# A change to a kernel

A Trainium2 kernel in raw Bass. Each change is traced through the code before it is run; then its result is given, and at the end why.

## The inputs

From the reference program:

~~~python
kernel_name = 'mk_cond_seq_d2_seqx_r2_78c132'
~~~

The reference program's inputs, by name, type and shape:

~~~text
x: float32 [4, 1024, 512]
cond_1024: float32 [4, 512]
L0_cond_ada_w: float32 [512, 3072]
L0_cond_ada_b: float32 [3072]
L0_cond_ssm_w1: float32 [512, 512]
L0_cond_ssm_b1: float32 [512]
L0_cond_ssm_w2: float32 [512, 512]
L0_cond_ssm_b2: float32 [512]
L0_cond_ff_w1: float32 [512, 1024]
L0_cond_ff_b1: float32 [1024]
L0_cond_ff_w2: float32 [1024, 512]
L0_cond_ff_b2: float32 [512]
L1_cond_ln_g: float32 [512]
L1_cond_ln_b: float32 [512]
L1_cond_Wg: float32 [512, 512]
L1_cond_bg: float32 [512]
L1_cond_Wb: float32 [512, 512]
L1_cond_bb: float32 [512]
L1_cond_Wqkv: float32 [1536, 512]
L1_cond_bqkv: float32 [1536]
L1_cond_Wp: float32 [512, 512]
L1_cond_bp: float32 [512]
L1_cond_W1: float32 [2048, 512]
L1_cond_b1: float32 [2048]
L1_cond_W2: float32 [512, 2048]
L1_cond_b2: float32 [512]
~~~

## The kernel

This version passes the check below. Parts that the changes do not touch are left out, as marked.

~~~python
from contextlib import ExitStack
import concourse.bass as bass
from concourse import mybir
P = 128
B, N, D = 4, 1024, 512
T = B * N
FF = 2 * D
H, HD = 16, 32
KT = D // P
FT = FF // P
CH = 512
NCH = T // CH
TT = CH // P
G = B * KT
HG = P // HD
KC = N // P
QH = N // CH
RING = 3
# ... lines 19 to 34 left out
HI, LO = 0, 1
TERMS = ((HI, HI), (HI, LO), (LO, HI))
# ... lines 37 to 40 left out
def split_product(pe, out, stationary, moving, start, stop):
    for n, (a, b) in enumerate(TERMS):
        last = pe.matmul(out, stationary(a), moving(b), start=start and n == 0, stop=stop and n == len(TERMS) - 1)
    return last
# ... lines 45 to 48 left out
def early(nc, *specs):
    with ExitStack() as ctx:
        return [ctx.enter_context(nc.sbuf_tensor(*spec)) for spec in specs]
def load_stack(eng, sh, qs, ks, g, slot):
    for row, part in enumerate((HI, LO, HI)):
        src = sh.qk_d[1, part, g].rearrange("(j d) n -> d j n", d=HD)
        eng.dma_start(ks[HD * row:HD * (row + 1), slot].bitcast(F32), src).then_inc(sh.stack_loaded[slot], 16)
    for half in range(QH):
        for row, part in enumerate((HI, HI, LO)):
            src = sh.qk_d[0, part, g, :, half * CH:(half + 1) * CH].rearrange("(j d) n -> d j n", d=HD)
            eng.dma_start(qs[HD * row:HD * (row + 1), slot, half].bitcast(F32), src).then_inc(sh.stack_loaded[slot], 16)
def load_attended(eng, sh, s):
    for k in range(KT):
        eng.dma_start(sh.projection_a[s % A_RING][:, k].bitcast(F32),
                      sh.at_d[KT * (s // QH) + k, s % QH]).then_inc(sh.a_loaded[s % A_RING], 16)
def load_residual(eng, sh, s):
    eng.dma_start(sh.projection_x[s % A_RING], sh.x2_d[s * CH:(s + 1) * CH].rearrange("(t p) d -> p t d", p=P)).then_inc(sh.x_loaded[s % A_RING], 16)
def load_style(eng, sh, b):
    for i in range(2):
        eng.dma_start(sh.style[:, b % 2, i], sh.rows_d[2 + i, b].partition_broadcast(P)).then_inc(sh.st_loaded[b % 2], 16)
def project_chunk(pe, sh, s):
    a = sh.projection_a[s % A_RING]
    pe.wait_ge(sh.a_loaded[s % A_RING], 16 * KT * (s // A_RING + 1))
    for t in range(TT):
        acc = sh.ps[4 * (s % 2) + t]
        if s >= 2:
            pe.wait_ge(sh.h1_ready, TT * (s - 2) + t + 1)
        add_bias(pe, sh, acc[:])
        for k in range(KT):
            ins = split_product(pe, acc[:], lambda part: a[:, k, part, t * P:(t + 1) * P], lambda part: sh.wp[:, part, k, :], False, k == KT - 1)
        ins.then_inc(sh.p_done, 1)
def split_in_place(eng, sh, n):
    return eng.tensor_tensor(sh.w0[:, LO, n, :], sh.w0_raw[:, LO, n, :], sh.w0[:, HI, n, :].bitcast(F32), ALU.subtract)
def raw_weight(sh, weights, n):
    return sh.w0_raw[:, LO, n, :].rearrange("p (k n) -> p k n", n=weights[n].shape[-1])
def setup_stage(nc, sh, x_in, cond_t, ada_w, wg_t, wb_t, row_bias, lngb, colpack, neg_mask, ident_in, weights):
    with ExitStack() as ctx:
        def sb(name, shape, dt=F32):
            return ctx.enter_context(nc.sbuf_tensor(name, shape, dt))
        def sem(name):
            return ctx.enter_context(nc.semaphore(name))
        SLOTS = 4
# ... lines 91 to 121 left out
        ps = sh.ps
# ... lines 123 to 136 left out
        def _(act):
# ... lines 138 to 140 left out
            act.dma_start(sh.cols[:], colpack).then_inc(consts_loaded, 16)
# ... lines 142 to 144 left out
            act.dma_start(sh.ident[:], ident_in).then_inc(consts_loaded, 16)
# ... lines 146 to 148 left out
            for n in range(2):
                act.wait_ge(raw_loaded[n], 16)
                nc.scalar.copy(sh.w0[:, HI, n, :], sh.w0_raw[:, LO, n, :]).then_inc(w_hi, 1)
        @block.tensor
        def _(pe):
            def turn_rows():
# ... lines 155 to 157 left out
                for i, row in enumerate(TURNED):
                    for k in range(KT):
                        at = (i * KT + k) * B
                        last = pe.transpose(ps[0][:, at:at + B], rows[:, row, k * P:(k + 1) * P], sh.ident[0:B, 0:B])
                last.then_inc(turned_ready, 1)
            pe.wait_ge(cond_loaded, 16)
            for n, row in enumerate(ROW_ORDER):
# ... lines 165 to 170 left out
                for k in range(KT):
                    last = pe.matmul(ps[n][0:B, :], act_t[:, k, :], mod_w[:, n % SLOTS, k, :], start=k == 0, stop=k == KT - 1)
                last.then_inc(row_ps_ready, 1)
        @block.vector
        def _(dve):
# ... lines 176 to 179 left out
            nc.vector.scalar_tensor_tensor(sh.bias_rows[:], br_hi[:].bitcast(F32), mask2[:, 0:1], br_raw[:], ALU.mult, ALU.add)
# ... lines 181 to 187 left out
            for t in range(TT):
                nc.vector.tensor_scalar(sh.xn1[:, t, :], sh.xa[:, t, :], mv[:, t, 0:1], rstd[:, t:t + 1],
                                        ALU.subtract, ALU.mult).then_inc(xn_ready, 1)
            for n, row in enumerate(ROW_ORDER):
# ... lines 192 to 197 left out
                nc.vector.scalar_tensor_tensor(rows[:, row, :], ps[n][0:B, :], one, rows[:, row, :], ALU.add, ALU.add).then_inc(rows_ready, 1)
                if row in (GATE_MSA, GATE_MLP):
                    bias = BIAS_MSA if row == GATE_MSA else BIAS_MLP
                    dve.wait_ge(rows_ready, n + 1)
                    nc.vector.tensor_tensor(rows[:, bias, :], rows[:, bias, :], rows[:, row, :], ALU.mult).then_inc(bias_gated, 1)
                if n == 1:
                    dve.wait_ge(rows_ready, 2)
                    nc.vector.tensor_tensor(rows[:, SLN_S, :], rows[:, GAMMA, :], lngb4[:, 0, :], ALU.mult).then_inc(gb_step, 1)
                    nc.vector.tensor_tensor(rows[:, SLN_T, :], rows[:, GAMMA, :], lngb4[:, 1, :], ALU.mult).then_inc(gb_step, 1)
                    dve.wait_ge(gb_step, 2)
                    nc.vector.tensor_tensor(rows[:, SLN_T, :], rows[:, SLN_T, :], rows[:, BETA, :], ALU.add).then_inc(gb_step, 1)
            dve.wait_ge(turned_ready, 1)
            nc.vector.tensor_copy(sh.mod[:].rearrange("p a k b -> p (a k b)"), ps[0][:, 0:len(TURNED) * KT * B]).then_inc(mod_ready, 1)
        @block.gpsimd
        def _(pool):
# ... lines 213 to 217 left out
            nc.gpsimd.tensor_tensor(ve[:], mv[:, :, 1], sh.eps[:, 0], ALU.add).then_inc(ve_ready, 1)
# ... lines 219 to 221 left out
            for row in SPREAD_ORDER:
                if row in ROW_ORDER:
                    pool.wait_ge(rows_ready, ROW_ORDER.index(row) + 1)
                elif row in (BIAS_MSA, BIAS_MLP):
# ... lines 226 to 231 left out
def l0_stage(nc, sh, x_in, weights, wqkv):
    with ExitStack() as ctx:
        def sb(name, shape, dt=F32):
            return ctx.enter_context(nc.sbuf_tensor(name, shape, dt))
        def sem(name):
            return ctx.enter_context(nc.semaphore(name))
# ... lines 238 to 255 left out
        turned = [sem("l0_t1_done"), sem("l0_t2_done")]
# ... lines 257 to 277 left out
        ps = sh.ps
# ... lines 279 to 295 left out
        def _(sp):
# ... lines 297 to 311 left out
            def store(s, slot):
                if isinstance(s, int) and s == NCH - 1:
                    for t in range(TT):
                        sp.wait_ge(x2_ready, TT * s + t + 1)
                        sp.dma_start(x2_v[s][:, t], x1[:, slot, t]).then_inc(x1_free, 16)
                    return
                sp.wait_ge(x2_ready, TT * (s + 1))
                sp.dma_start(x2_v[s], x1[:, slot]).then_inc(x1_free, 16)
# ... lines 320 to 342 left out
        def _(pe):
            def turn(which, s, half):
                for t in range(TT):
# ... lines 346 to 349 left out
                    for k in range(KT):
                        last = pe.transpose(half[k][:, t * P:(t + 1) * P], xn[which][:, t, k * P:(k + 1) * P], sh.ident[:])
                    last.then_inc(turned[which], 1)
            def to_features(w, src, n_in, ms, half, done):
                for n, m in enumerate(ms):
                    for k in range(n_in):
                        last = split_product(pe, half[n][:], lambda a: w[a][:, k, m * P:(m + 1) * P],
                                             lambda a: src[:, a, k, :], k == 0, k == n_in - 1)
                    last.then_inc(done, 1)
            def to_tokens(w, src, n_in, half, ready_from, done, between=None):
                def add(t, k):
# ... lines 361 to 370 left out
                for t in range(TT):
                    add(t, n_in - 2)
                    add(t, n_in - 1).then_inc(done, 1)
            def second_ff(s, half, at=U_F1, between=None):
                pe.wait_ge(gt_full, uses(s, at) + TT)
# ... lines 376 to 422 left out
        def _(act):
# ... lines 424 to 438 left out
            def step(s, parity, b, b_next, last):
                lo, hi = banks(parity, 0), banks(parity, 1)
                gelu(ACT.Gelu, l1_done, s, U_L1, range(KT), C_B1, lo)
                if isinstance(s, int) and s == 0:
                    for n in range(2, 6):
                        act.wait_ge(ff_loaded[n - 2], 16)
                        nc.scalar.copy(sh.w0[:, HI, n, :], sh.w0_raw[:, LO, n, :]).then_inc(ff_hi, 1)
# ... lines 446 to 456 left out
            for c in range(3):
                act.wait_ge(qkv_loaded[c], 16)
                nc.scalar.copy(sh.w0[:, HI, c, :], sh.w0_raw[:, LO, c, :]).then_inc(qkv_hi, 1)
        @block.vector
        def _(dve):
            def hi_parts(u0, n, dst):
                for i in range(n):
                    dve.wait_ge(gt_full, u0 + i + 1)
                    nc.vector.tensor_copy(dst[:, HI, i, :], gt[:, i % 2, :]).then_inc(gt_hi, 1)
# ... lines 466 to 472 left out
            def ln_apply(which, s, src, dst=None):
                dst = xn[which] if dst is None else dst
                dve.wait_ge(rstd_ready[which], s + which)
                for t in range(TT):
                    if which == 1 and not (isinstance(s, int) and s == 0):
                        dve.wait_ge(turned[which], TT * (s - 1) + t + 1)
                    nc.vector.tensor_scalar(dst[:, t, :], src[:, t, :], mv[:, which, t, 0:1], rstd[:, which, t:t + 1],
                                            ALU.subtract, ALU.mult).then_inc(xn_ready[which], 1)
            def residual(which, s, half, src, dst, done, ready):
                for t in range(TT):
                    dve.wait_ge(done, TT * s + t + 1)
                    dve.wait_ge(biased[which], TT * s + t + 1)
                    nc.vector.tensor_tensor(half[t][:], half[t][:], gate[:, which, :], ALU.mult).then_inc(gated[which], 1)
                    dve.wait_ge(gated[which], TT * s + t + 1)
                    nc.vector.tensor_tensor(dst[:, t, :], half[t][:], src[:, t, :], ALU.add).then_inc(ready, 1)
# ... lines 488 to 530 left out
        def _(pool):
            def lo_parts(u0, n, dst):
                for i in range(n):
                    pool.wait_ge(gt_hi, u0 + i + 1)
                    nc.gpsimd.tensor_tensor(dst[:, LO, i, :], gt[:, i % 2, :], dst[:, HI, i, :].bitcast(F32),
                                            ALU.subtract).then_inc(gt_lo, 1)
            def inv_std(which, s, eps=0):
                s = s - (1 - which)
                pool.wait_ge(mv_ready[which], TT * (s + 1))
                nc.gpsimd.tensor_tensor(ve[:, which, :], mv[:, which, :, 1], sh.eps[:, eps], ALU.add).then_inc(ve_ready[which], 1)
                pool.wait_ge(ve_ready[which], s + 1)
                nc.gpsimd.tensor_tensor(rstd[:, which, :], ve[:, which, :], sh.minus_half[:], ALU.pow).then_inc(rstd_ready[which], 1)
            def add_gated_bias(which, s, b, tokens):
# ... lines 544 to 548 left out
                for t in range(TT):
                    nc.gpsimd.tensor_tensor(tokens[:, t, :], tokens[:, t, :], gated_bias[:, which, :], ALU.add).then_inc(biased[which], 1)
# ... lines 551 to 553 left out
            def step(s, parity, b, b_prev, last):
                first = isinstance(s, int) and s == 0
# ... lines 556 to 578 left out
def qkv_stage(nc, sh):
    with ExitStack() as ctx:
        def sb(name, shape, dt=F32):
            return ctx.enter_context(nc.sbuf_tensor(name, shape, dt))
        def sem(name):
            return ctx.enter_context(nc.semaphore(name))
# ... lines 585 to 601 left out
        turned = sem("qk_turned")
# ... lines 603 to 609 left out
        ps = sh.ps
# ... lines 611 to 613 left out
        def _(sp):
# ... lines 615 to 633 left out
            sp.wait_ge(sh.stack_loaded[RING - 1], 16 * STACK_LOADS)
        @block.tensor
        def _(pe):
            def turn(s, lo=0):
                if lo is not None:
                    pe.wait_ge(qk_lo, lo)
                for t in range(TT):
                    pe.wait_ge(xn_ready, TT * s + t + 1)
                    for k in range(KT):
                        last = pe.transpose(ps[k][:, t * P:(t + 1) * P], xn[:, t, k * P:(k + 1) * P], sh.ident[:])
                    last.then_inc(turned, 1)
            def step(s, parity, last):
                first = isinstance(s, int) and s == 0
                if first:
                    pe.wait_ge(gt_full, KT)
                for k in range(KT if first else 0):
                    pe.wait_ge(gt_hi, k + 1)
                    pe.wait_ge(gt_lo, k + 1)
                    for m in range(KT):
                        ins = split_product(pe, ps[m][:], lambda a: w[:, a, 0, k, m * P:(m + 1) * P],
# ... lines 654 to 658 left out
                for m in range(KT if first else 0, NM):
                    if m >= KT and not (isinstance(s, int) and s == 0):
                        pe.wait_ge(v_ready, TT * (s - 1) + m - KT + 1)
                    for k in range(KT):
                        ins = split_product(pe, ps[m][:], lambda a: w[:, a, m // KT, k, (m % KT) * P:(m % KT + 1) * P],
                                            lambda a: nt[:, parity, a, k, :], k == 0, k == KT - 1)
                    ins.then_inc(qk_done, 1)
                if not last:
                    turn(s + 1, NM * s + KT)
                for t in range(TT):
                    pe.wait_ge(qk_lo, NM * s + KT + t + 1)
                    out = ps[KT + t]
# ... lines 671 to 681 left out
        def _(act):
            def styled(s, b):
                for k in range(KT):
                    waits = [(turned, TT * (s + 1))]
                    if not (isinstance(s, int) and s == 0):
                        waits += [(gt_hi, KT * (s - 1) + k + 1), (gt_lo, KT * (s - 1) + k + 1)]
                    wait_apart(act, sh.act_passed, waits)
                    nc.scalar.activation(gt[:, k, :], ps[k][:], ACT.Identity,
                                         bias=sh.mod[:, 5, k, bass.ds(b, 1)],
                                         scale=sh.mod[:, 4, k, bass.ds(b, 1)]).then_inc(gt_full, 1)
            def step(s, b, b_next, half):
                for m in range(NM):
                    act.wait_ge(qk_done, NM * s + m + 1)
                    act.wait_ge(qk_free, 16 * NM * (s + 1))
                    nc.scalar.activation(qk[:, m, HI, :], ps[m][:], ACT.Identity,
                                         bias=sh.cols[:, C_BQ + m:C_BQ + m + 1]).then_inc(qk_hi, 1)
                if b_next is not None:
                    styled(s + 1, b_next)
                def store(t):
                    act.wait_ge(v_ready, TT * s + t + 1)
                    dst = sh.v_d[bass.ds(KT * b, KT), :, half * TT + t, :]
                    act.dma_start(dst.rearrange("g p f -> p g f"),
                                  v[:, t, :].rearrange("p (g f) -> p g f", g=KT)).then_inc(v_free, 16)
                for t in range(TT):
                    store(t)
# ... lines 707 to 715 left out
        def _(dve):
            def norm(s, slot, loads):
# ... lines 718 to 724 left out
                for t in range(TT):
                    dve.wait_ge(turned, TT * (s - 1) + t + 1)
                    nc.vector.tensor_scalar(xn[:, t, :], x[slot][:, t, :], mv[:, t, 0:1], rstd[:, t:t + 1],
                                            ALU.subtract, ALU.mult).then_inc(xn_ready, 1)
            def hi_parts(s, parity):
                for k in range(KT):
                    dve.wait_ge(gt_full, KT * s + k + 1)
                    nc.vector.tensor_copy(nt[:, parity, HI, k, :], gt[:, k, :]).then_inc(gt_hi, 1)
            def step(s, parity, loads):
                if loads is not None:
                    norm(s + 1, 1 - parity, loads)
                for m in range(NM):
                    dve.wait_ge(qk_hi, NM * s + m + 1)
                    nc.vector.scalar_tensor_tensor(qk[:, m, LO, :], ps[m][:], sh.cols[:, C_BQ + m:C_BQ + m + 1],
                                                   qk[:, m, HI, :].bitcast(F32), ALU.add, ALU.subtract).then_inc(qk_lo, 1)
                if loads is not None:
                    hi_parts(s + 1, 1 - parity)
                if isinstance(s, int) and s == 0:
                    dve.wait_ge(bv_loaded, 16)
                dve.wait_ge(v_free, 16 * TT * (s + 1))
                for t in range(TT):
                    dve.wait_ge(v_done, TT * s + t + 1)
                    nc.vector.tensor_tensor(v[:, t, :], ps[KT + t][:], bv[:], ALU.add).then_inc(v_ready, 1)
# ... lines 748 to 755 left out
            nc.vector.memset(sh.early_ks[96:98, RING - 1].bitcast(F32), 1.0)
# ... lines 757 to 761 left out
        def _(pool):
            def inv_std(s):
                pool.wait_ge(mv_ready, TT * s)
                nc.gpsimd.tensor_tensor(ve[:], mv[:, :, 1], sh.eps[:, 1], ALU.add).then_inc(ve_ready, 1)
                pool.wait_ge(ve_ready, s)
                nc.gpsimd.tensor_tensor(rstd[:], ve[:], sh.minus_half[:], ALU.pow).then_inc(rstd_ready, 1)
            def lo_parts(s, parity):
                for k in range(KT):
                    pool.wait_ge(gt_hi, KT * s + k + 1)
                    nc.gpsimd.tensor_tensor(nt[:, parity, LO, k, :], gt[:, k, :],
                                            nt[:, parity, HI, k, :].bitcast(F32), ALU.subtract).then_inc(gt_lo, 1)
# ... lines 773 to 778 left out
                inv_std(2 * b + 1)
                lo_parts(2 * b + 1, 1)
def attention_stage(nc, sh, wp_t):
    with ExitStack() as ctx:
        def sb(name, shape, dt=F32):
            return ctx.enter_context(nc.sbuf_tensor(name, shape, dt))
        def sem(name):
            return ctx.enter_context(nc.semaphore(name))
# ... lines 787 to 798 stand in the diff
        sh.projection_a = [a01[:, 0], a01[:, 1], a23[:, 0], a23[:, 1]]
        sh.projection_x = [x01[:, 0], x01[:, 1], x23[:, 0], x23[:, 1]]
        sb("at_stacks_place", [P, 2 * RING * HG * N])
        qs, ks = sh.early_qs, sh.early_ks
        v = sb("at_v", [P, RING, KC, P])
        probs = sb("at_probs", [P, 4, HG, CH])
        psum2 = sb("at_pair", [P, 2, HG, CH])
        av_sb = sb("at_av_sb", [P, QH, CH])
        den_sb = sb("at_den_sb", [P, QH, CH])
        rden = sb("at_rden", [P, QH, CH])
        den_c = sb("at_den_c", [P, QH, DW])
        rden_c = sb("at_rden_c", [P, QH, DW])
        prod = sb("at_prod", [P, QH, CH])
        out = sb("at_out", [P, QH, 2, CH], F32R)
        mrow = sb("at_mrow", [P, QH, UNITS])
        neg_t = sb("at_neg_t", [UNITS, 2, P])
        ones_col = sb("at_ones_col", [P, HD])
        wp_raw = psum2[:, 0]
        stack_loaded = sh.stack_loaded
        negm_loaded = sem("at_negm_loaded")
        ones_ready, ones_col_ready = sem("at_ones_ready"), sem("at_ones_col_ready")
        et_done, exp_done = sem("at_et_done"), sem("at_exp_done")
        e_done, max_done = sem("at_e_done"), sem("at_max_done")
        mrow_clear = sem("at_mrow_clear")
# ... lines 823 to 829 stand in the diff
        rden_loaded = [sem(f"at_rden_loaded{i}") for i in range(QH)]
        last_hi = sem("at_last_hi")
# ... lines 832 to 840 stand in the diff
            return QH * g + h + 1
        def groups(eng, group):
            group(0, 2, nth=0, first=True)
            with eng.Fori(0, 4) as k:
                for i in range(RING):
                    group(3 * k + i + 1, i, nth=k + (i + 2) // RING)
            group(13, 0, nth=4)
            group(14, 1, nth=5, load=False)
            group(15, 2, load=False, with_next=False)
        def units_of_step(g, slot, i, with_next):
            if i >= SWITCH and not with_next:
                return []
            whose, at = (g + 1, (slot + 1) % RING) if i >= SWITCH else (g, slot)
            n = 2 * ((i - SWITCH) % STEPS)
            return [(whose, at, (n + a) // UNITS, (n + a) % UNITS, QH * UNITS * whose + n + a) for a in range(2)]
        FIRST_UNITS = 2 * LEAD
        block = ctx.enter_context(nc.Block())
        @block.sync
        def _(sp):
            def load_group(g, slot):
                load_stack(sp, sh, qs, ks, g, slot)
                load_v(g, slot)
            def load_v(g, slot):
                sp.dma_start(v[:, slot], sh.v_d[g]).then_inc(stack_loaded[slot], 16)
            def place_neg(g, slot, half):
                sp.wait_ge(negt_taken, halves(g, half))
                for part in range(2):
# ... lines 868 to 874 stand in the diff
                sp.sem_inc(sh.sp_passed, 1)
                sp.dma_start(den_c[:, half],
                             den_sb[0:P:HD, half].rearrange("j (r c) -> j r c", c=DW)).then_inc(den_spread[half], 16)
            def widen_rden(g, half):
                first = isinstance(g, int) and g == 0
                sp.wait_ge(rden_ready, halves(g, half))
                if not first:
                    sp.sem_inc(sh.sp_passed, 1)
                    sp.wait_ge(rden_loaded[half], 16 * HG * g)
# ... lines 884 to 886 left out
                if not first:
                    sp.sem_inc(sh.sp_passed, 1)
                    sp.wait_ge(out_hi, halves(g, half) - 2)
                sp.sem_inc(sh.sp_passed, 1)
                for j in range(HG):
                    sp.dma_start(rden[HD * j:HD * (j + 1), half],
                                 sh.rden_d[half, j].partition_broadcast(HD)).then_inc(rden_loaded[half], 16)
            def store(g, half):
                sp.wait_ge(out_ready, halves(g, half))
                sp.dma_start(sh.at_d[g, half], out[:, half].bitcast(F32)).then_inc(out_free[half], 16)
            def group(g, slot, nth=None, first=False, load=True, with_next=True):
                if not with_next:
                    sp.wait_ge(av_done, STEPS * g)
                    for half in range(QH):
                        sp.wait_ge(out_free[half], 16 * (KT + 1))
                    for half in range(QH):
                        load_attended(sp, sh, half)
                        load_residual(sp, sh, half)
                    for b in range(2):
                        load_style(sp, sh, b)
                if not first and load:
# ... lines 908 to 923 stand in the diff
            load_group(2, 1)
            groups(sp, group)
            for half in range(QH):
                store(G - 1, half)
            for half in range(QH):
                sp.wait_ge(sh.a_loaded[half], 16 * KT)
                sp.wait_ge(sh.x_loaded[half], 16)
                sp.wait_ge(sh.st_loaded[half], 32)
        @block.tensor
        def _(pe):
            def max_unit(unit, keys):
                g, slot, half, u, n = unit
                j, c = u // TT, u % TT
                if keys == 0 and not (isinstance(n, int) and n < 2):
# ... lines 938 to 952 stand in the diff
                pe.wait_ge(exp_done, HG * (STEPS * g + i + 1))
                if kc == 0 and not (isinstance(g, int) and g == 0 and i == 0):
                    pe.wait_ge(av_taken, QH * g + i // KC)
                for j in range(HG):
                    rows = slice(HD * j, HD * (j + 1))
# ... lines 958 to 989 stand in the diff
                    if with_next and i == SWITCH:
# ... lines 991 to 1016 stand in the diff
                    turn_max(0, 0)
                for keys in range(2):
                    max_unit((0, RING - 1, n // UNITS, n % UNITS, n), keys)
            pe.wait_ge(ones_ready, 1)
# ... lines 1021 to 1032 stand in the diff
            project_chunk(pe, sh, 0)
        @block.scalar
        def _(act):
            def take_av(g, half):
                act.wait_ge(av_done, STEPS * g + KC * (half + 1))
# ... lines 1038 to 1048 stand in the diff
                        act.wait_ge(av_done, STEPS * g + i - 3)
# ... lines 1050 to 1070 stand in the diff
                dve.wait_ge(e_done, 2 * (n + 1))
                nc.vector.tensor_reduce(mrow[:, half, u:u + 1], e_ps[u % 2], AX.XY, ALU.max).then_inc(max_done, 1)
            def negate_max(g, half):
# ... lines 1074 to 1082 stand in the diff
                    dve.wait_ge(rden_stored[half], 16 * g)
                nc.vector.reciprocal(rden_c[:, half], den_c[:, half]).then_inc(rden_ready, 1)
            def group(g, slot, nth=None, first=False, load=True, with_next=True):
                for i in range(STEPS):
                    units = units_of_step(g, slot, i, with_next)
                    for unit in units[0:1]:
                        take_max(*unit)
                    if i == TURN[1]:
                        negate_max(g, 1)
                    if with_next and i == TURN[0]:
# ... lines 1093 to 1101 stand in the diff
            nc.vector.memset(neg_t[:], 0.0).then_inc(mrow_clear, 1)
            dve.wait_ge(mrow_clear, 2)
            dve.sem_inc(out_free[0], 16)
            dve.sem_inc(out_free[1], 16)
            for n in range(FIRST_UNITS):
                take_max(0, RING - 1, n // UNITS, n % UNITS, n)
# ... lines 1108 to 1114 stand in the diff
            dve.wait_ge(av_taken, halves(G - 1, 1))
            dve.wait_ge(out_ready, halves(G - 1, 1) - 2)
            dve.wait_ge(out_free[1], 16 * G)
            nc.vector.tensor_tensor(out[:, 1, HI], av_sb[:, 1], rden[:, 1], ALU.mult).then_inc(last_hi, 1)
            nc.vector.tensor_tensor(prod[:, 1], av_sb[:, 1], rden[:, 1], ALU.mult).then_inc(last_hi, 1)
            dve.wait_ge(last_hi, 2)
            dve.wait_ge(out_ready, halves(G - 1, 0))
            nc.vector.tensor_tensor(out[:, 1, LO], prod[:, 1], out[:, 1, HI].bitcast(F32), ALU.subtract).then_inc(out_ready, 1)
        @block.gpsimd
        def _(pool):
            def multiply(g, half):
                pool.wait_ge(av_taken, halves(g, half))
                pool.wait_ge(rden_loaded[half], 16 * HG * (g + 1))
                nc.gpsimd.tensor_tensor(prod[:, half], av_sb[:, half], rden[:, half], ALU.mult).then_inc(prod_ready, 1)
            def round_off(g, half):
                pool.wait_ge(out_free[half], 16 * (g + 1))
                nc.gpsimd.tensor_tensor(out[:, half, HI], av_sb[:, half], rden[:, half], ALU.mult).then_inc(out_hi, 1)
            def remain(g, half):
                pool.wait_ge(prod_ready, halves(g, half))
                pool.wait_ge(out_hi, halves(g, half))
# ... lines 1135 to 1140 stand in the diff
                        if pair == 1:
                            remain(g - 1, 0)
                        if pair == 3:
                            multiply(g - 1, 1)
                        if pair == 4:
                            round_off(g - 1, 1)
                        if pair == 5:
# ... lines 1148 to 1158 stand in the diff
            nc.gpsimd.tensor_tensor(sh.wp[:, LO], wp_raw[:], sh.wp[:, HI].bitcast(F32), ALU.subtract).then_inc(wp_lo, 1)
            pool.wait_ge(wp_lo, 1)
            groups(pool, group)
            multiply(G - 1, 0)
            round_off(G - 1, 0)
            remain(G - 1, 0)
PROJECTION_TILES = (("o_x01", [P, 2, TT, D], F32), ("o_a23", [P, 2, KT, 2, CH], F32R), ("o_a01", [P, 2, KT, 2, CH], F32R),
                    ("o_x23", [P, 2, TT, D], F32), ("o_style", [P, 2, 2, D], F32))
PROJECTION_WORDS = 2 * 2 * TT * D + 2 * 2 * KT * 2 * CH + 2 * 2 * D
def out_stage(nc, sh, y_out):
    with ExitStack() as ctx:
        def sb(name, shape, dt=F32):
            return ctx.enter_context(nc.sbuf_tensor(name, shape, dt))
        def sem(name):
            return ctx.enter_context(nc.semaphore(name))
# ... lines 1174 to 1191 left out
        def _(sp):
            def load_chunk(s):
                if s >= A_RING:
                    sp.wait_ge(p_done, TT * (s - A_RING + 1))
                if s == LAST - 1:
                    for half in range(QH):
                        sp.wait_ge(sh.out_free[half], 16 * (G + 1))
# ... lines 1199 to 1202 left out
            def store(s):
                sp.wait_ge(y_ready, TT * (s + 1))
                sp.dma_start(y_v[s], z[:, s % 2]).then_inc(z_free[s % 2], 16)
            for s in range(2, A_RING):
                load_chunk(s)
            for s in range(LAST):
                if s + A_RING < NCH:
                    load_chunk(s + A_RING)
                if s >= 1:
                    store(s - 1)
                if s % 2 == 0 and 2 <= s < NCH - 2:
                    load_style(sp, sh, s // 2 + 1)
            store(LAST - 1)
# ... lines 1216 to 1221 left out
        def _(pe):
            for s in range(1, NCH):
                project_chunk(pe, sh, s)
        @block.vector
        def _(dve):
            def add_residual(s, t):
                dve.wait_ge(p_done, TT * s + t + 1)
                nc.vector.tensor_tensor(h1[:, s % 2, t, :], sh.ps[4 * (s % 2) + t][:], sh.projection_x[s % A_RING][:, t, :], ALU.add).then_inc(h1_ready, 1)
# ... lines 1230 to 1234 left out
            def centre(s, t):
                dve.wait_ge(mv_ready, TT * s + t + 1)
                nc.vector.scalar_tensor_tensor(z[:, s % 2, t, :], h1[:, s % 2, t, :], mv[:, s % 2, t, 0:1],
                                               sh.style[:, s // 2 % 2, 0], ALU.subtract, ALU.mult).then_inc(centred, 1)
            def finish(s, t):
                dve.wait_ge(centred, TT * s + t + 1)
                dve.wait_ge(h1t_ready, TT * s + t + 1)
                nc.vector.scalar_tensor_tensor(z[:, s % 2, t, :], z[:, s % 2, t, :], rstd[:, s % 2, t:t + 1], h1t[:, t, :],
                                               ALU.mult, ALU.add).then_inc(y_ready, 1)
# ... lines 1244 to 1267 left out
        def _(pool):
            def inv_std(s):
                pool.wait_ge(mv_ready, TT * (s + 1))
                nc.gpsimd.tensor_tensor(ve[:], mv[:, s % 2, :, 1], sh.eps[:, 1], ALU.add).then_inc(ve_ready, 1)
                pool.wait_ge(ve_ready, s + 1)
                nc.gpsimd.tensor_tensor(rstd[:, s % 2], ve[:], sh.minus_half[:], ALU.pow).then_inc(rstd_ready, 1)
            def add_shift(s, t, after):
# ... lines 1275 to 1277 left out
                nc.gpsimd.tensor_tensor(h1t[:, t, :], h1[:, s % 2, t, :], sh.style[:, s // 2 % 2, 1], ALU.add).then_inc(h1t_ready, 1)
# ... lines 1279 to 1287 left out
def build(nc, x, cond_t, ada_w, wg_t, wb_t, row_bias, lngb, colpack, biasrows, neg_mask, ident, w1, w2, fw1, fw2, wqkv, wp_t, y,
          stages=5):
    with ExitStack() as ctx:
        sh = Shared()
        def sb(name, shape, dt=F32):
            return ctx.enter_context(nc.sbuf_tensor(name, shape, dt))
        sh.psum = ctx.enter_context(nc.psum_tensor("banks", [P, 8, CH], F32))
        sh.ps = [sh.psum[:, i] for i in range(8)]
        sh.ident = sb("ident_sb", [P, P])
        sh.cols = sb("cols", [P, NCOL])
        sh.mod = sb("mod", [P, len(TURNED), KT, B])
        sh.ones2 = sb("ones2", [2, P], F32R)
        sh.bias_rows = sb("bias_rows", [2, D], F32R)
        sh.minus_half = sb("minus_half", [P, TT])
        sh.eps = sb("eps", [P, 2, TT])
        sh.act_passed, sh.dve_passed, sh.pe_passed, sh.sp_passed = (ctx.enter_context(nc.semaphore(f"{e}_passed")) for e in ("act", "dve", "pe", "sp"))
        sh.biasrows_in = biasrows
        sh.rows_d = nc.dram_tensor("rows_scratch", [len(SPREAD), B, D], F32, kind="Internal").ap()
        sh.x2_d = nc.dram_tensor("x2_scratch", [T, D], F32, kind="Internal").ap()
        sh.qk_d = nc.dram_tensor("qk_scratch", [2, 2, G, P, N], F32, kind="Internal").ap()
        sh.v_d = nc.dram_tensor("v_scratch", [G, P, KC, P], F32, kind="Internal").ap()
        sh.rden_d = nc.dram_tensor("rden_scratch", [QH, HG, CH], F32, kind="Internal").ap()
        sh.at_d = nc.dram_tensor("attn_scratch", [G, QH, P, 2, CH], F32, kind="Internal").ap()
# ... lines 1311 to 1313 left out
        sh.stack_loaded = [ctx.enter_context(nc.semaphore(f"stack_loaded{i}")) for i in range(RING)]
        sh.a_loaded, sh.x_loaded, sh.st_loaded = ([ctx.enter_context(nc.semaphore(f"o_{n}_loaded{i}")) for i in range(size)]
                                                  for n, size in (("a", A_RING), ("x", A_RING), ("st", 2)))
        sh.out_free = [ctx.enter_context(nc.semaphore(f"at_out_free{i}")) for i in range(QH)]
        sh.p_done, sh.h1_ready = (ctx.enter_context(nc.semaphore("o_" + n)) for n in ("p_done", "h1_ready"))
        sh.early_qs, sh.early_ks = early(nc, ("early_qs", [P, RING, QH, HG, CH], F32R), ("early_ks", [P, RING, HG, N], F32R))
# ... lines 1320 to 1334 left out
        sh.wp = ctx.enter_context(nc.sbuf_tensor("wp", [P, 2, KT, D], F32R, side="right"))
# ... lines 1336 to 1339 left out
def layout(i):
# ... lines 1341 to 1343 left out
    cols = lambda v: v.reshape(-1, P).T
# ... lines 1345 to 1376 left out
~~~

## The check

Each version is built for the chip and then run in the instruction-level simulator with its race detector on. The run must end, and the outputs must be finite and agree with the reference within bounds. A version can fail by a data race, a semaphore race, a deadlock, NaN or inf, wrong values, a read of memory that it has not written, or a refusal by the build. The simulator fills memory that was never written with NaN and refuses most reads of bytes that still belong to an earlier tile.

## Change 1, to the kernel above

~~~diff
--- before.py
+++ after.py
@@ -787,12 +787,12 @@
         STEPS = QH * KC
         PAIRS = STEPS // 2
         UNITS = HG * TT
-        LEAD = 13
+        LEAD = 12
         SWITCH = STEPS - LEAD
-        TURN = (SWITCH + KC + 1, SWITCH + 1)
+        TURN = (SWITCH + KC, SWITCH)
         PARTS = 2
         DC = CH // PARTS
-        DEN_STEP = KC // 2 - 1
+        LAG = 2
         ROWS = P // HG
         DW = CH // ROWS
         x01, a23, a01, x23, sh.style = early(nc, *PROJECTION_TILES)
@@ -823,7 +823,7 @@
         mrow_turned, negt_hi, negt_taken = sem("at_mrow_turned"), sem("at_negt_hi"), sem("at_negt_taken")
         av_done, av_taken = sem("at_av_done"), sem("at_av_taken")
         pair_ready = sem("at_pair_ready")
-        den_done, den_taken = sem("at_den_done"), sem("at_den_taken")
+        den_done, den_added = sem("at_den_done"), sem("at_den_added")
         den_spread = [sem(f"at_den_spread{i}") for i in range(QH)]
         rden_ready = sem("at_rden_ready")
         rden_stored = [sem(f"at_rden_stored{i}") for i in range(QH)]
@@ -832,9 +832,10 @@
         prod_ready, out_hi, out_ready = sem("at_prod_ready"), sem("at_out_hi"), sem("at_out_ready")
         wp_loaded, wp_split, wp_lo = sem("at_wp_loaded"), sem("at_wp_split"), sem("at_wp_lo")
         out_free = sh.out_free
-        et = sh.ps[0:2]
-        e_ps = [sh.psum[:, 2:4], sh.psum[:, 4:6]]
-        av_ps, den_ps = sh.ps[6], sh.ps[7]
+        et = sh.ps[0:3]
+        e_ps = [sh.psum[:, 3:5], sh.psum[:, 5:7]]
+        av_ps = sh.ps[7]
+        EVEN_SLOTS, ODD_SLOTS, SHARED_SLOT = (0, 1, 2, 1), (2, 0, 1, 2), 0
         SOFTMAX_SCALE = float(D) ** -0.5
         LOADS = 16 * (STACK_LOADS + 1)
         def halves(g, h):
@@ -868,7 +869,7 @@
                     dst = qs[96 + part:97 + part, slot, half].bitcast(F32).rearrange("o j (c q) -> o (j c) q", q=P)
                     sp.dma_start(dst, neg_t[:, part]).then_inc(negm_loaded, 16)
             def spread_den(g, half):
-                sp.wait_ge(den_taken, halves(g, half))
+                sp.wait_ge(den_added, PAIRS // 2 * halves(g, half))
                 if not (isinstance(g, int) and g == 0):
                     sp.sem_inc(sh.sp_passed, 1)
                     sp.wait_ge(rden_ready, halves(g, half) - 2)
@@ -908,16 +909,17 @@
                     sp.wait_ge(av_done, STEPS * g)
                     load_group(g + 2, (slot + 2) % RING)
                 if not first:
-                    store(g - 1, 0)
                     spread_den(g - 1, 1)
                 place_neg(g, slot, 1)
                 if not first:
                     widen_rden(g - 1, 1)
-                    store(g - 1, 1)
+                    store(g - 1, 0)
                 spread_den(g, 0)
                 if with_next:
                     place_neg(g + 1, (slot + 1) % RING, 0)
                 widen_rden(g, 0)
+                if not first:
+                    store(g - 1, 1)
             load_v(0, RING - 1)
             load_group(1, 0)
             place_neg(0, RING - 1, 0)
@@ -938,15 +940,19 @@
                     pe.wait_ge(max_done, n - 1)
                 pe.matmul(e_ps[u % 2][:, keys, :], qs[0:96, slot, half, j, c * P:(c + 1) * P],
                           ks[0:96, slot, j, keys * CH:(keys + 1) * CH], start=True, stop=True).then_inc(e_done, 1)
+            def shared_slot_free(g, i):
+                pe.wait_ge(exp_done, HG * (STEPS * g + i) + 1)
             def turn_max(g, half):
                 pe.wait_ge(max_done, UNITS * halves(g, half))
-                if not (isinstance(g, int) and g == 0):
-                    pe.wait_ge(den_taken, halves(g, half) - 2)
-                pe.transpose(den_ps[0:UNITS, 0:P], mrow[:, half], sh.ident[:]).then_inc(mrow_turned, 1)
+                pe.transpose(et[SHARED_SLOT][0:UNITS, 0:P], mrow[:, half], sh.ident[:]).then_inc(mrow_turned, 1)
             def energies(g, slot, i, j):
-                if not (isinstance(g, int) and HG * (STEPS * g + i) + j < 2):
-                    pe.wait_ge(exp_done, HG * (STEPS * g + i) + j - 1)
-                pe.matmul(et[j % 2][:], ks[0:98, slot, j, (i % KC) * P:(i % KC + 1) * P],
+                e = HG * (STEPS * g + i) + j
+                taken = e - 1 if (i % 2, j) in ((0, 3), (1, 0)) else e - 2
+                if not (isinstance(g, int) and e < 3):
+                    pe.wait_ge(exp_done, taken)
+                if (i % 2, j) == (1, 1) and not (isinstance(g, int) and g == 0 and i // 2 < LAG):
+                    pe.wait_ge(den_added, PAIRS * g + i // 2 - LAG + 1)
+                pe.matmul(et[(EVEN_SLOTS, ODD_SLOTS)[i % 2][j]][:], ks[0:98, slot, j, (i % KC) * P:(i % KC + 1) * P],
                           qs[0:98, slot, i // KC, j, :], start=True, stop=True).then_inc(et_done, 1)
             def av(g, slot, i):
                 kc = i % KC
@@ -958,32 +964,38 @@
                     last = pe.matmul(av_ps[rows, :], v[:, slot, kc, rows], probs[:, kc % 4, j, :],
                                      start=kc == 0, stop=kc == KC - 1)
                 last.then_inc(av_done, 1)
-            def den(g, pair, parts, turned=None):
+            def den(g, pair, bank, sums, turned=None):
                 pe.wait_ge(pair_ready, PAIRS * g + pair + 1)
-                n = pair % (KC // 2)
-                if n == 0 and not (isinstance(g, int) and g == 0 and pair == 0):
-                    pe.wait_ge(den_taken, QH * g + pair // (KC // 2))
                 if turned is not None:
                     pe.wait_ge(negt_taken, turned)
-                for part in parts:
+                for part in reversed(range(PARTS)):
                     cols = slice(DC * part, DC * (part + 1))
-                    for j in range(HG):
-                        last = pe.matmul(den_ps[HD * j:HD * (j + 1), cols], ones_col[:], psum2[:, pair % 2, j, cols],
-                                         start=n == 0 and part == 0, stop=n == KC // 2 - 1 and part == PARTS - 1)
-                    if part == PARTS - 1:
-                        last.then_inc(den_done, 1)
-            def den_of_step(g, i, with_next):
-                if i == KC // 2:
+                    for n, tile in enumerate(sums):
+                        for j in range(HG):
+                            last = pe.matmul(bank[HD * j:HD * (j + 1), cols], ones_col[:], tile[:, j, cols],
+                                             start=part == PARTS - 1 and n == 0, stop=part == 0 and n == len(sums) - 1)
+                last.then_inc(den_done, 1)
+            def burst(g, slot, i, first, with_next):
+                if i == 0 and first:
                     return
-                if i == KC // 2 + 1:
-                    den(g, 0, range(PARTS), halves(g, 1))
-                elif i == KC + KC // 2 + 1:
-                    den(g, PAIRS // 2, range(PARTS), halves(g + 1, 0) if with_next else None)
-                elif i > KC // 2 and i != KC + KC // 2:
-                    den(g, (i - KC // 2) // 2, [i % 2])
+                whose, at, step = (g, slot, i) if i else (g - 1, (slot + 2) % RING, STEPS)
+                av(whose, at, step - 2)
+                shared_slot_free(g, i)
+                turned = None
+                if i == TURN[1]:
+                    turn_max(g, 1)
+                    turned = halves(g, 1)
+                if i == TURN[0] and with_next:
+                    turn_max(g + 1, 0)
+                    turned = halves(g + 1, 0)
+                av(whose, at, step - 1)
+                pair = i // 2 - LAG
+                if pair >= 0:
+                    den(g, pair, et[SHARED_SLOT], [psum2[:, pair % 2]], turned)
+                elif not first:
+                    den(g - 1, PAIRS + pair, et[SHARED_SLOT], [psum2[:, pair % 2]])
             def group(g, slot, nth=None, first=False, load=True, with_next=True):
                 nxt = (slot + 1) % RING
-                prev = (slot + 2) % RING
                 for i in range(STEPS):
                     if i % KC == 0:
                         pe.wait_ge(negm_loaded, 32 * halves(g, i // KC))
@@ -991,26 +1003,11 @@
                         pe.wait_ge(stack_loaded[nxt], LOADS * (nth + 1))
                     products = [(unit, keys) for unit in units_of_step(g, slot, i, with_next) for keys in range(2)]
                     for j in range(HG):
-                        if j < 2:
-                            for product in products[j:j + 1]:
-                                max_unit(*product)
+                        for product in products[j:j + 1]:
+                            max_unit(*product)
+                        if j == HG - 1 and i % 2 == 0:
+                            burst(g, slot, i, first, with_next)
                         energies(g, slot, i, j)
-                        if j >= 2:
-                            for product in products[j:j + 1]:
-                                max_unit(*product)
-                        if j == 1:
-                            if i >= 1:
-                                av(g, slot, i - 1)
-                            elif not first:
-                                av(g - 1, prev, STEPS - 1)
-                            if i == TURN[1]:
-                                turn_max(g, 1)
-                            if with_next and i == TURN[0]:
-                                turn_max(g + 1, 0)
-                            if i >= KC // 2:
-                                den_of_step(g, i, with_next)
-                            elif not first:
-                                den(g - 1, PAIRS - 2 + i // 2, [i % 2])
             pe.wait_ge(stack_loaded[RING - 1], 16 * STACK_LOADS)
             for n in range(FIRST_UNITS):
                 if n == UNITS + 2:
@@ -1021,12 +1018,9 @@
             pe.wait_ge(ones_col_ready, 1)
             pe.wait_ge(stack_loaded[RING - 1], LOADS)
             groups(pe, group)
-            av(G - 1, RING - 1, STEPS - 1)
-            den(G - 1, PAIRS - 2, range(PARTS))
-            for n in (2, 3):
-                for j in range(HG):
-                    last = pe.matmul(den_ps[HD * j:HD * (j + 1), :], ones_col[:], probs[:, n, j, :], start=False, stop=n == 3)
-            last.then_inc(den_done, 1)
+            for i in (STEPS - 2, STEPS - 1):
+                av(G - 1, RING - 1, i)
+            den(G - 1, PAIRS - 2, et[2], [psum2[:, 0], probs[:, 2], probs[:, 3]])
             pe.wait_ge(wp_lo, 1)
             pe.wait_ge(exp_done, HG * STEPS * G)
             pe.wait_ge(max_done, QH * UNITS * G)
@@ -1038,11 +1032,6 @@
                 if not (isinstance(g, int) and g == 0):
                     act.wait_ge(out_hi, halves(g, half) - 2)
                 nc.scalar.activation(av_sb[:, half], av_ps[:], ACT.Copy, scale=SOFTMAX_SCALE).then_inc(av_taken, 1)
-            def take_den(g, half):
-                act.wait_ge(den_done, KC // 2 * halves(g, half))
-                if not (isinstance(g, int) and g == 0):
-                    act.wait_ge(den_spread[half], 16 * g)
-                nc.scalar.copy(den_sb[:, half], den_ps[:]).then_inc(den_taken, 1)
             def group(g, slot, nth=None, first=False, load=True, with_next=True):
                 for i in range(STEPS):
                     if not (first and i < 4):
@@ -1050,21 +1039,16 @@
                         act.wait_ge(pair_ready, PAIRS * g + (i - 4) // 2 + 1)
                     for j in range(HG):
                         act.wait_ge(et_done, HG * (STEPS * g + i) + j + 1)
-                        nc.scalar.activation(probs[:, i % 4, j, :], et[j % 2][:], ACT.Exp).then_inc(exp_done, 1)
-                        if j == 1 and i == KC:
+                        nc.scalar.activation(probs[:, i % 4, j, :], et[(EVEN_SLOTS, ODD_SLOTS)[i % 2][j]][:], ACT.Exp).then_inc(exp_done, 1)
+                        if j == 2 and i == KC:
                             take_av(g, 0)
-                        if j == 1 and i == 0 and not first:
+                        if j == 2 and i == 0 and not first:
                             take_av(g - 1, 1)
-                    if i == KC // 2 - 1 and not first:
-                        take_den(g - 1, 1)
-                    if i == KC + KC // 2 - 1:
-                        take_den(g, 0)
             act.dma_start(wp_raw[:], wp_t.rearrange("(k p) n -> p k n", p=P)).then_inc(wp_loaded, 16)
             act.wait_ge(wp_loaded, 16)
             nc.scalar.copy(sh.wp[:, HI], wp_raw[:]).then_inc(wp_split, 1)
             groups(act, group)
             take_av(G - 1, 1)
-            take_den(G - 1, 1)
         @block.vector
         def _(dve):
             def take_max(g, slot, half, u, n):
@@ -1074,9 +1058,19 @@
                 dve.wait_ge(mrow_turned, halves(g, half))
                 if not (isinstance(g, int) and g == 0 and half == 0):
                     dve.wait_ge(negm_loaded, 32 * (halves(g, half) - 1))
-                nc.vector.tensor_scalar(neg_t[:, HI].bitcast(F32R), den_ps[0:UNITS, 0:P], -1.0, None, ALU.mult).then_inc(negt_hi, 1)
+                nc.vector.tensor_scalar(neg_t[:, HI].bitcast(F32R), et[SHARED_SLOT][0:UNITS, 0:P], -1.0, None, ALU.mult).then_inc(negt_hi, 1)
                 dve.wait_ge(negt_hi, halves(g, half))
-                nc.vector.scalar_tensor_tensor(neg_t[:, LO], den_ps[0:UNITS, 0:P], -1.0, neg_t[:, HI], ALU.mult, ALU.subtract).then_inc(negt_taken, 1)
+                nc.vector.scalar_tensor_tensor(neg_t[:, LO], et[SHARED_SLOT][0:UNITS, 0:P], -1.0, neg_t[:, HI], ALU.mult, ALU.subtract).then_inc(negt_taken, 1)
+            def add_den(g, pair, bank=et[SHARED_SLOT]):
+                half, n = divmod(pair, PAIRS // 2)
+                dve.wait_ge(den_done, PAIRS * g + pair + 1)
+                if n == 0:
+                    if not (isinstance(g, int) and g == 0):
+                        dve.wait_ge(den_spread[half], 16 * g)
+                    nc.vector.tensor_copy(den_sb[:, half], bank[:]).then_inc(den_added, 1)
+                else:
+                    dve.wait_ge(den_added, PAIRS * g + pair)
+                    nc.vector.tensor_tensor(den_sb[:, half], bank[:], den_sb[:, half], ALU.add).then_inc(den_added, 1)
             def invert(g, half):
                 dve.wait_ge(den_spread[half], 16 * (g + 1))
                 if not (isinstance(g, int) and g == 0):
@@ -1093,9 +1087,14 @@
                         negate_max(g + 1, 0)
                     for unit in units[1:2]:
                         take_max(*unit)
-                    if i == DEN_STEP + 2 and not first:
+                    pair = i // 2 - LAG
+                    if i % 2 == 0 and pair >= 0:
+                        add_den(g, pair)
+                    elif i % 2 == 0 and not first:
+                        add_den(g - 1, PAIRS + pair)
+                    if i == 5 and not first:
                         invert(g - 1, 1)
-                    if i == KC + DEN_STEP + 2:
+                    if i == KC + 5:
                         invert(g, 0)
             nc.vector.memset(ones_col[:], 1.0).then_inc(ones_col_ready, 1)
             nc.vector.memset(mrow[:], 0.0).then_inc(mrow_clear, 1)
@@ -1108,7 +1107,8 @@
                 if n == UNITS + 1:
                     negate_max(0, 0)
             groups(dve, group)
-            dve.wait_ge(den_taken, halves(G - 1, 1))
+            add_den(G - 1, PAIRS - 2, et[2])
+            dve.wait_ge(den_added, PAIRS * G - 1)
             dve.wait_ge(out_hi, halves(G - 1, 1) - 2)
             nc.vector.reciprocal(rden[:, 1], den_sb[:, 1]).then_inc(rden_ready, 1)
             dve.wait_ge(rden_ready, halves(G - 1, 1))
@@ -1135,6 +1135,11 @@
                 nc.gpsimd.tensor_tensor(out[:, half, LO], prod[:, half], out[:, half, HI].bitcast(F32), ALU.subtract).then_inc(out_ready, 1)
             def group(g, slot, nth=None, first=False, load=True, with_next=True):
                 for pair in range(PAIRS if with_next else PAIRS - 1):
+                    pool.wait_ge(exp_done, HG * (STEPS * g + 2 * pair + 2))
+                    if not (first and pair < 2):
+                        pool.wait_ge(den_done, PAIRS * g + pair - 1)
+                    a = 2 * pair % 4
+                    nc.gpsimd.tensor_tensor(psum2[:, pair % 2], probs[:, a], probs[:, a + 1], ALU.add).then_inc(pair_ready, 1)
                     if not first:
                         if pair == 0:
                             round_off(g - 1, 0)
@@ -1148,11 +1153,6 @@
                             remain(g - 1, 1)
                     if pair == PAIRS - 1:
                         multiply(g, 0)
-                    pool.wait_ge(exp_done, HG * (STEPS * g + 2 * pair + 2))
-                    if not (first and pair < 2):
-                        pool.wait_ge(den_done, PAIRS * g + pair - 1)
-                    a = 2 * pair % 4
-                    nc.gpsimd.tensor_tensor(psum2[:, pair % 2], probs[:, a], probs[:, a + 1], ALU.add).then_inc(pair_ready, 1)
             nc.gpsimd.memset(ks[96:98, 0:RING - 1].bitcast(F32), 1.0).then_inc(ones_ready, 1)
             pool.wait_ge(ones_ready, 1)
             pool.wait_ge(wp_split, 1)
~~~

### Trace

1. The diff, hunk by hunk.
 - Constants: LEAD 13→12, so SWITCH = 16−12 = 4 and TURN = (12, 4). DEN_STEP goes; LAG = 2.
 - Semaphores: `den_taken` becomes `den_added`.
 - Banks: `et` = 0..2, `e_ps` = 3-4 and 5-6, `av_ps` = 7. The denominator bank goes; slot tables and SHARED_SLOT 0 appear.
 - SP: `spread_den` waits on `den_added`; the stores move later.
 - PE: new `energies`, `shared_slot_free`, `den`, `burst`, and tail.
 - ACT: loses `take_den`; `take_av` comes after j == 2.
 - DVE: `add_den` added; `invert` at 5 and 13.
 - Pool: the pair add moves to the front of each pair.

2. Slot rotation. Even steps use slots 0,1,2,1 and odd steps 2,0,1,2. The sequence over two steps is 0,1,2,1,2,0,1,2, then 0 again. Previous uses:
 - (0,0) slot 0: last energy use is (1,1), e−3.
 - (0,1) slot 1: (1,2), e−3. (0,2) slot 2: (1,3), e−3.
 - (0,3) slot 1: (0,1), e−2. (1,0) slot 2: (0,2), e−2.
 - (1,1) slot 0: (0,0), e−5. (1,2) slot 1: (0,3), e−3. (1,3) slot 2: (1,0), e−3.
 An e−3 predecessor needs exp_done ≥ e−2; an e−2 predecessor needs e−1. `taken` matches all eight. The first group skips e < 3; e = 3 waits for 2, meaning exps 0 and 1. ACT reads with the same table.

3. Slot 0 between (0,0) and (1,1) is the shared window. The burst runs before energies(i,3) on even i. `shared_slot_free` waits exp_done ≥ HG·(16g+i)+1, the exp of (i,0). The turn transpose, then den, write bank 0. Energy (1,1) waits den_added ≥ 8g·2... PAIRS = 8, so 8g + i//2 − 1. For g=0, i=5: 0+2−2+1 = 1, the add of pair 0. Burst i=4 issues den pair 0, so this matches. For g=1, i=1: 8+0−1 = 7, which is pair 6 of g=0, issued at burst i=0 as PAIRS−2 = 6. Good.

4. Does `turn_max` conflict with `negate_max` before den overwrites? den waits `negt_taken` ≥ halves. At i=4, `turn_max(g,1)` waits max_done ≥ 16·(2g+2). UNITS = HG·TT = 16. The lead is 12 steps, 24 units, so steps 4..15 of g−1 take units 0..23 of g; steps 0..3 take 24..31. PE issues those products at steps 0..3, all before burst i=4. DVE takes two units per step; at i = TURN[1] = 4, units[0:1] is now unit 0 of g+1, then `negate_max(g,1)`. Unit 31 was taken at step 3. At i=12: units 0..15 of g+1 are done by steps 4..11, so `turn_max(g+1,0)` fits.
 mrow: DVE at steps 4.. writes mrow for g+1 half 0, while the turn reads half 1. Half 1 of g+1 is rewritten from step 12, after the turn at step 4 and negt_taken. Half 0 rewritten at step 4 follows the turn at the previous step 12, which `negate_max` waited for. Ordered.

5. Does DVE block PE in a cycle? At step 4, DVE takes product unit 0 of g+1, first half, whose e_done needs both keys issued at j=0,1 of step 4, before the burst. Then `negate_max` waits mrow_turned, raised in the burst. Burst before the turn: av(2) needs exp of step 2; fine. `negate_max` needs negm_loaded ≥ 32·(halves−1), i.e. the earlier place_neg: for (g,1), the place for (g,0). SP issued that at group g−1 and it can land. The second unit of step 4 is taken after the negate; its products are issued at j = 2,3 before the burst, and PE's `max_unit` wait is max_done ≥ n−1, where n−1 counts unit n−2. For unit 1 of the step, n−2 is the previous step's second unit. Satisfied. Then `add_den` after units[1:2] awaits den_done from that burst, with turned waiting on negt_taken already done.

6. place_neg(g,1) must be loaded before PE at step 8: energies(8,0) come after `negm_loaded ≥ 32·halves(g,1)`. SP order in group g: load wait av_done ≥ 16g, load_group, spread_den(g−1,1), place_neg(g,1), widen(g−1,1), store(g−1,0), spread_den(g,0).
 - av_done ≥ 16g: av(g−1,15) is in burst i=0. Good.
 - spread_den(g−1,1) waits den_added ≥ 4·2g = 8g: pair 7 of g−1, den at burst i=2, add_den at DVE step 2. Good.
 - It also waits rden_ready ≥ halves−2, an earlier invert.
 - place_neg(g,1) waits negt_taken at step 4. DVE steps 0..4 do not wait on SP except `add_den` den_spread and negm.

7. `add_den` with n == 0 waits den_spread[half] ≥ 16·g. For pair 0 at step 4 of g: spread of (g−1,0), issued in group g−1. For pair 4 at step 12: den_spread[1] ≥ 16g, spread (g−1,1), issued early in group g. Before overwriting, the spread DMA read has landed. `invert(g−1,1)` at step 5 waits den_spread[1] ≥ 16g; SP gets there before place_neg. Does SP's spread need DVE step ≥5? No. `invert(g,0)` at 13 waits den_spread[0] ≥ 16(g+1): SP spread_den(g,0) needs den_added ≥ 4(2g+1) = 8g+4: pair 3, at step i=10. Before it, SP does widen(g−1,1) and store(g−1,0): rden_ready after step 5, out_ready for (g−1,0).

8. Pool chain for the moved pieces: pair 0 add first, then round_off(g−1,0), then remain(g−1,0) at pair 1, multiply(g−1,1) at 3, round_off(g−1,1) at 4, remain(g−1,1) at 5 by the listing. multiply(g−1,1) waits rden_loaded[1], from SP widen(g−1,1).
 Pool pair p add waits exp of steps 2p, 2p+1 and den_done ≥ 8g+p−1, pair p−2's den, issued at burst i=2p. Exp of step 2p+1 depends on that burst anyway.
 round_off(g−1,0) waits out_free[0] ≥ 16g. out_free[0] starts with 16 from DVE; store(g−2,0) is the (g)th 16. That store now sits in group g−1 after widen(g−2,1). Reachable.
 remain(g−1,0) → out_ready 2(g−1)+1, then SP store(g−1,0) in group g.
 SP widen(g−1,1) waits `out_hi` ≥ halves(g−1,1)−2, of (g−2,1): done. Next: round_off(g−1,1) waits out_free[1] ≥ 16g, store(g−2,1), now last in SP group g−1, after widen(g−1,0). widen(g−1,0) needs invert at step 13 and out_hi ≥ 2(g−1)−1, round_off(g−2,1), pair 4 of g−1. SP issues the store and the widen before its group g begins.

9. ACT waits. At i ≥ 4 it waits av_done ≥ 16g+i−3 and pair_ready ≥ 8g+(i−4)//2+1. At step i, av(i−4) must be done. Bursts at even b issue av(b−2), av(b−1). ACT at i=4 needs av_done 1: av(0) in burst 2. At i=5: av(1), burst 2. At i=6: av(2), burst 4. Burst 4 precedes energies(4,3), no dependence on exp of step 6. Good.
 For i < 4 with g ≥ 1: step 0 needs av of 12, burst 14; step 2 needs av(14) of g−1, burst i=0. pair_ready: ACT step 0 needs pair 6 of the previous group (floor(−4/2) = −2, +1 gives 8g−1), added by pool at pair 6. Step 2 needs pair 7; pool's pair 7 add is now ahead of its `multiply(g,0)`. Good.

10. take_av(g,0) at i=8 after j=2's exp: waits av_done ≥ 16g+8, av(7), in burst 8 before energies(8,3). That burst's `av` order: av(6), shared_slot_free, av(7). ACT has exp (8,0..2) done before waiting, and PE needs only (8,0). av(7) has its exp wait on step 7. Good. The next kc==0 av(8) at burst 10 waits av_taken ≥ 2g+1; energies (8,3),(9,*) need exp, ACT proceeds after take_av. take_av(g−1,1) at i=0 j=2 needs av(g−1,15) in burst 0. Its `out_hi` ≥ halves−2, round_off(g−2,1). Good; take_av(g,0) needs out_hi 2g−1, round_off(g−1,0) at pool pair 0.

11. Den group: the outer loop over reversed parts 1,0, with start at part 1, n=0 only and stop at part 0. Each part is one 256-column half. Start is given for four j, each a different 32-partition quadrant, and by the Trainium skill on PSUM it clears the whole bank × quadrant bits; part 0 then overwrites clear columns. Start on part 1 clears all; part 0's first n overwrites. The tail has three sums, each accumulating within a part. Correct. The transposition by `turn_max` into the same bank leaves bits set, later cleared by part 1. Simulator handling of a start=False onto columns was used before with part 0 then part 1.

12. Tail. The last group has `pair in range(PAIRS−1)`: pool adds pairs 0..6. ACT's step-15 waits on pair_ready (15−4)//2+1 = 6. Burst 14 does pair 5. Tail den is pair 6 with psum2[:,0] (6%2 = 0) plus probs 2, 3, which are steps 14 and 15. Bank 2: last energy there is (15,3). den waits pair_ready 8·15+7 = 127, whose add waited exps of steps up to 13 only. av(14), av(15) on PE wait exp_done for HG·(240+16), all exps including (15,3) in bank 2. Closed. project_chunk's writes to ps[0..3] follow exp_done and max_done waits; lines between are hidden, as ps[2] is read by DVE `add_den(..., et[2])`.

13. Who guards ps[2] in project_chunk(0)? Its t=2 uses ps[2], with no h1_ready wait for s < 2. Previously bank 7 held den and project_chunk(1) used ps[4..7] in out_stage. Printed waits: wp_lo, exp_done, max_done, then the hunk boundary shows `pe.wait_ge(max_done, ...)` at new 1026, one unshown line at most, then project_chunk(pe, sh, 0). New lines 1024-1026 are wp_lo, exp_done, max_done; the next hunk starts at new 1032 with take_av's wait. The printed before-file has line 1032 ending the hunk and then `project_chunk`, so nothing in PE's tail waits on den_added before it. However a_loaded[0] = 16·KT is waited first: load_attended(sh, 0) reads at_d chunks s=0 loaded after av_done 16·15; that does not follow from the add of pair 6. So bank 2 has add_bias at t=2 unordered with DVE's `add_den(G−1, 6, et[2])`.

14. Could something implied order them? add_den waits den_done 127, on PE just before. project_chunk's waits are wp_lo, exp_done, max_done, a_loaded[0]: none comes from DVE's last add. max_done's last increment is on DVE before it. t=0 and t=1 do take time: 2 tiles × (bias + 12 matmuls of 512 columns), about 25 matmuls at roughly 216 ns, over 5 µs, while the add takes under 1 µs after den. A detector that works by actual overlap would not see it; one working by happens-before would. DVE before the add may also be held by den_added only, so the time margin is large. In the old tail, den_ps[7] was not touched by project_chunk(0), and out_stage's Block boundary ordered the rest.

15. Forecast. Rotation, window, cycle and tail sums hold. The one riskiest access is project_chunk(0) rewriting bank 2, t=2, against the DVE read in `add_den(G − 1, PAIRS − 2, et[2])`; no printed semaphore closes it, since exp_done and max_done cover only ACT exps and energies maxima. If the detector orders by semaphores, this is a race on every schedule.

Verdict before the run: it fails with a data race (chance of passing: 32 in 100).

### Result

The version failed with a data race.

~~~text
PsumBankConflict: PSUM bank conflict (core 0): PE WRITE(banks) and the earlier DVE READ(banks) both use PSUM bank 2, partitions 0-31, and nothing orders them: the earlier instruction is DVE instruction #1471 and engine PE is only synchronized with DVE instructions through #1470.
Prior Instruction I-12807 : DVE TensorTensor wait:S[at_den_added]>=126 out=[dt.float32@at_den_sb_set+512:[[1024, 128], [1, 512]]] in=[dt.float32@banks_set+1024:[[4096, 128], [1, 512]], dt.float32@at_den_sb_set+512:[[1024, 128], [1, 512]]] op=AluOpType.add  update:S[at_den_added]++1
Current Instruction I-9708 :  PE Matmult out=[dt.float32@banks_set+1024:[[4096, 128], [1, 512]]] in=[dt.float32r@bias_rows_set:[[512, 2], [1, 512]], dt.float32r@ones2_set:[[128, 2], [1, 128]]] start_tensor_calc=True stop_tensor_calc=False tile_size=(32, 128) tile_position=(0, 0) 
~~~

## Trying a fix

Step 13 found it: DVE #1471 (I-12807, bank 2, waiting for `at_den_added` at 126) is the tail `add_den`; PE I-9708 is `add_bias` in `project_chunk(pe, sh, 0)`. PE stands ordered only through #1470. PE must wait for the 127th increment, `PAIRS * G - 1`.

~~~diff
--- before.py
+++ after.py
@@ -1025,4 +1025,5 @@
             pe.wait_ge(exp_done, HG * STEPS * G)
             pe.wait_ge(max_done, QH * UNITS * G)
+            pe.wait_ge(den_added, PAIRS * G - 1)
             project_chunk(pe, sh, 0)
         @block.scalar
~~~

The tail add raises `den_added` to 127, its last count, so bank 2 is read before any projection write. That add needs only `den_done`, already issued by PE, and the 126th add, so no cycle arises. Banks 0, 1 and 3 are covered by the energies' `den_added` wait, `exp_done` and `max_done`. What remains is a later fault, in wrong values or in the projection stage, which the stopped run could not show. Chance of passing: 88 in 100.

The patched version passed the check.

The run confirms the cure, though it was not made on a chip: PE now waits for the tail add's own increment before projecting. The wait is a little earlier than bank 2 needs, so it also holds the tiles at t = 0 and t = 1, which use banks 0 and 1; a wait just before t = 2, for chunk 0 alone and with `den_added` handed to `project_chunk`, would let those two tiles overlap the add. All of the change's hunks stay.

## Why change 1 failed

The rule comes from the Trainium skill's PSUM page: accesses by two engines to one bank and quadrant must be ordered, and an overlap is a hardware error that can give wrong data. Before the change the last denominator sum sat in bank 7, which `project_chunk(pe, sh, 0)` does not write, and `exp_done` and `max_done` covered banks 0 to 3. On a chip two tiles of matmuls run first, so whether the accesses would actually overlap is unclear.

The trace in hindsight. Step 13 decided it, naming bank 2, t = 2 and `add_den`. False:
- Step 8: "round_off(g−2,1), pair 4 of g−1". out_hi 2(g−1)−1 = 2g−3 is halves(g−2, 0), so it is round_off(g−2,0), at pair 0 of group g−1.
- Step 12: "lines between are hidden". The printed hunk ends with the `max_done` wait and `project_chunk(pe, sh, 0)` follows at once, so step 13's "one unshown line at most" is zero.
- Step 14: "held by den_added only". The add also waits for `den_done` ≥ 127.

Step 14's times and its block-boundary remark are guesses. Its doubt about overlap against semaphore order is settled: the check objects to missing order, and the patched version, which adds one wait, passed.

To carry over. When a change moves an accumulation into a PSUM bank that the next phase reuses, check that the next phase's first write to that bank and quadrant is ordered after the new final read, by that read's own increment or by one that follows from it, and not only after the bank's former readers.
